# A change to a kernel

A Trainium2 kernel in raw Bass for eight cores. Each change is traced through the code before it is run; then its result is given, and at the end why.

## The inputs

From the reference program:

~~~python
kernel_name = 'mk_seq_preln_d1_jaxref_1024_4ed132'
~~~

The reference program's inputs, by name, type and shape, before any split over the cores:

~~~text
L0_attn_x: float32 [8, 2048, 1024]
L0_attn_wq: float32 [16, 64, 64]
L0_attn_wk: float32 [16, 64, 64]
L0_attn_wv: float32 [16, 64, 64]
L0_attn_w1: float32 [1024, 1024]
L0_attn_w2: float32 [1024, 1024]
L0_attn_gn_scale: float32 [1024]
L0_attn_gn_bias: float32 [1024]
L0_ffn_router_w: float32 [1024, 8]
L0_ffn_w1: float32 [8, 1024, 1024]
L0_ffn_w2: float32 [8, 1024, 1024]
L0_ffn_shared_gate_up: float32 [1024, 2048]
L0_ffn_shared_down: float32 [1024, 1024]
L0_ffn_shared_gate_w: float32 [1024, 1]
~~~

## The kernel

This version passes the check below. Parts that the changes do not touch are left out, as marked.

~~~python
import contextlib
import numpy as np
import ml_dtypes
import concourse.bass as bass
import concourse.mybir as mybir
from concourse.bass_utils import run_bass_kernel_spmd
F32 = mybir.dt.float32
BF16 = mybir.dt.bfloat16
I32 = mybir.dt.int32
AF = mybir.ActivationFunctionType
ALU = mybir.AluOpType
AXX = mybir.AxisListType.X
D = 1024
T = 2048
NH = 16
NE = 8
NT = 16
NG = 8
GT = 256
NX = 10
EPS = 1e-5
CENTER = 1024
EB = 5
CAP = 128 * EB
PAD = CAP
NSB = 256
OVC = 3
ENGINES = ("tensor", "vector", "scalar", "gpsimd", "sync")
class Tok:
    __slots__ = ("sem", "value")
    def __init__(self, sem, value):
        self.sem = sem
        self.value = value
def flat(ws):
    for w in ws:
        if w is None:
            continue
        if isinstance(w, Tok):
            yield w
        else:
            yield from flat(w)
class Prog:
    def __init__(self, nc, stack):
        self.nc = nc
        self.stack = stack
        self.main = {e: [] for e in ENGINES}
        self.rest = {e: [] for e in ENGINES}
        self.queue = self.main
        self.eng_sem = {e: self.sem("m_" + e) for e in ENGINES}
        self.count = {e: 0 for e in ENGINES}
        self.seen = {e: {} for e in ENGINES}
        self.dma_total = {}
    def sem(self, name):
        return self.stack.enter_context(self.nc.semaphore(name))
    def _waits(self, eng, ws):
        best = {}
        for w in flat(ws):
            if w.value > best.get(w.sem.name, (None, 0))[1]:
                best[w.sem.name] = (w.sem, w.value)
        out = []
        seen = self.seen[eng]
        for name, (sem, value) in best.items():
            if seen.get(name, 0) < value:
                seen[name] = value
                out.append((sem, value))
        return out
    def raw(self, eng, fn, *ws):
        need = self._waits(eng, ws)
        def go(e):
            for sem, value in need:
                e.wait_ge(sem, value)
            return fn(e)
        self.queue[eng].append(go)
    def op(self, eng, fn, *ws):
        sem = self.eng_sem[eng]
        self.count[eng] += 1
        self.raw(eng, lambda e: fn(e).then_inc(sem, 1), *ws)
        return Tok(sem, self.count[eng])
    def now(self, *engs):
        return [Tok(self.eng_sem[e], self.count[e]) for e in engs if self.count[e]]
    def dma(self, eng, sem, fn, *ws):
        total = self.dma_total.get(sem.name, 0) + 16
        self.dma_total[sem.name] = total
        self.raw(eng, lambda e: fn(e).then_inc(sem, 16), *ws)
        return Tok(sem, total)
class Banks:
    def __init__(self, banks):
        self.banks = banks
        self.toks = [None] * len(banks)
        self.i = 0
    def take(self):
        k = self.i % len(self.banks)
        self.i += 1
        tok = self.toks[k]
        assert tok != "held"
        self.toks[k] = "held"
        return k, self.banks[k], tok
    def done(self, k, tok):
        self.toks[k] = tok
def merged(*lists):
    keyed = []
    for n, steps in enumerate(lists):
        for i, s in enumerate(steps):
            keyed.append(((i + 0.5) / len(steps), n, i, s))
    keyed.sort(key=lambda x: x[:3])
    for x in keyed:
        x[3]()
def _gammas():
    lin = np.linspace(np.log(1.0 / 512.0), np.log(1.0 / 32.0), NH)
    return 1.0 - np.exp(lin)
def build():
    nc = bass.Bass("TRN2", target_bir_lowering=False)
    st = contextlib.ExitStack()
    def din(name, shape, dt=F32):
        return nc.dram_tensor(name, shape, dt, kind="ExternalInput").ap()
# ... lines 116 to 137 left out
    dout = nc.dram_tensor("out", [T + PAD, D], F32, kind="ExternalOutput").ap()
    dx2r = nc.dram_tensor("x2rd", [T + PAD, D], BF16).ap()
    dwb = nc.dram_tensor("wbd", [NE, 128, 16384], BF16).ap()
    dmeta = nc.dram_tensor("metad", [128 * NSB, 2], I32).ap()
    NPL = EB * NE + 4 * OVC * NE
    base = 16512
    END = 212832
    o = [0]
    def al(name, shape, dt, off=None):
        size = int(np.prod(shape[1:])) * (2 if dt == BF16 else 4)
        if off is None:
            off = o[0]
            o[0] += (size + 31) // 32 * 32
        return nc.alloc_sbuf_tensor_at(name, shape, dt, offset=base + off)
# ... lines 152 to 162 left out
    pos = al("pos", [128, 64], I32)
    meta = al("meta", [128, 2 * EB * NE], I32)
# ... lines 165 to 205 left out
    wdn = al("wdn_sb", [128, 8192], BF16)
    x2T = [al(f"x2T{i}", [128, 8 * GT], BF16) for i in range(2)]
    sgu = al("sgu", [128, 8 * GT], BF16)
# ... lines 209 to 218 left out
    xs = [al(f"xs{i}", [128, 1024], BF16, c1 + 2048 * i) for i in range(5)]
    c1 += 10240
    c3 = Z3 + 65536
    xst = [al("xst0", [128, 8 * CAP], BF16, c1), al("xst1", [128, 8 * CAP], BF16, c3)]
# ... lines 223 to 228 left out
    psum = [st.enter_context(nc.psum_tensor(f"P{k}", [128, 512], F32)) for k in range(8)]
    def as_bf(b):
        return b[:, :].bitcast(BF16)
# ... lines 232 to 241 left out
    s_sct = p.sem("s_sct")
    s_meta = p.sem("s_meta")
# ... lines 244 to 246 left out
    K = {}
    def load_x(t):
        K["x", t] = p.dma("sync", s_xr[t % NX], lambda e: e.dma_start(
            out=xr[t % NX][:, :], in_=dx[128 * t:128 * t + 128, :]), K.get(("out", t - NX)),
            [K[n] for n in ("abd0", "abd1", "vbd0", "vbd1")] if t >= 4 else None)
# ... lines 252 to 261 left out
    def cast_rows(dst, src):
        return lambda e: e.dma_start(out=dst[:, :].rearrange("p (k f) -> p k f", k=8),
                                     in_=src.rearrange("(k p) f -> p k f", p=128))
# ... lines 265 to 279 left out
    metad = dmeta[:, :].rearrange("(p b) c -> p b c", p=128)
    k_pad = p.dma("sync", s_w["pad"], lambda e: e.dma_start(out=metad[:, 0:NPL, :], in_=padv), k_m0)
    ex1v = ext1[:, :].rearrange("p (t c) -> p t c", c=2)
    ex2v = ext2[:, :].rearrange("p (t c) -> p t c", c=2)
    k_id = [p.op("gpsimd", lambda e, v=v: e.iota(
        v[:, :, 0:1].rearrange("p t c -> p (t c)"), pattern=[[128, 16]], base=0,
        channel_multiplier=1)) for v in (ex1v, ex2v)]
# ... lines 287 to 289 left out
        kb, bank, w = rot.take()
        def amm(e, hb_=hb_, bank=bank):
            for s in range(4):
                for o_ in range(2):
                    n = 2 * (4 * hb_ + s) + o_
                    last = e.matmul(bank[:, 128 * s + 64 * o_:128 * s + 64 * o_ + 64],
                                    wq_st[:, 128 * n:128 * n + 128],
                                    wk_st[:, 64 * n:64 * n + 64], start=True, stop=True,
                                    skip_group_check=True)
            return last
# ... lines 300 to 305 left out
    def stats(src, i, k_src):
        sv = stt[:, 12 * i:12 * i + 12]
        v = mv[:, 4 * i:4 * i + 4]
        a = [p.op("vector", lambda e, h=h: e.bn_stats(sv[:, 6 * h:6 * h + 6],
                                                     src[:, 512 * h:512 * h + 512]),
                  k_src, K.get(("mvfree", i))) for h in range(2)]
        k = p.op("vector", lambda e: e.bn_aggr(v[:, 0:2], sv), a)
        k = p.op("vector", lambda e: e.tensor_scalar(v[:, 1:2], v[:, 1:2], EPS, None, ALU.add), k)
        k = p.op("gpsimd", lambda e: e.tensor_tensor(v[:, 2:3], v[:, 1:2], mhalf[:, 0:1], ALU.pow),
                 k, k_mh)
        return k, v
    def shift(v, k):
        return p.op("vector", lambda e: e.scalar_tensor_tensor(
            v[:, 3:4], v[:, 0:1], -1.0, v[:, 2:3], ALU.mult, ALU.mult), k)
    def center():
        k = p.op("vector", lambda e: e.reduce_sum(
            wsm[:, 0:8], wv_st[:, :].rearrange("p (c f) -> p c f", c=8), axis=AXX), k_wst[3])
        k = p.op("vector", lambda e: e.tensor_scalar(
            wsm[:, 0:8], wsm[:, 0:8], 1.0 / 64, None, ALU.mult), k)
        for h in range(2):
            r = slice(64 * h, 64 * h + 64)
            k_vbd.append(p.op("vector", lambda e, h=h, r=r: e.tensor_tensor(
                v_bd[r, :].rearrange("p (c f) -> p c f", c=8)[:, :, 64 * h:64 * h + 64],
                wv_st[r, :].rearrange("p (c f) -> p c f", c=8)[:, :, 64 * h:64 * h + 64],
                wsm[r, 0:8].unsqueeze(2).broadcast_to([64, 8, 64]), ALU.subtract), k, k_z))
            K[f"vbd{h}"] = k_vbd[-1]
    def t0_steps(g):
        steps = []
        par = g % 2
        for i in range(2):
            t = 2 * g + i
            def s_a(t=t, i=i):
                if t + 2 < NT and ("x", t + 2) not in K:
                    load_x(t + 2)
                K["st1", t] = stats(xr[t % NX], t % 2, K["x", t])
            def s_b(t=t, i=i):
                k, v = K["st1", t]
                k = shift(v, k)
                K["ln1", t] = p.op("scalar", lambda e: e.activation(
                    xn[t % 4][:, :], xr[t % NX][:, :], AF.Identity, bias=v[:, 3:4], scale=v[:, 2:3]),
                    k, K.get(("U", t - 4)))
                K["mvfree", t % 2] = K["ln1", t]
            def s_c(t=t, i=i):
                kb, bank, w = rot.take()
                bv = as_bf(bank)
                def tr(e):
                    for k in range(8):
                        last = e.transpose(bv[:, 128 * k:128 * k + 128],
                                           xn[t % 4][:, 128 * k:128 * k + 128], eye[:, :])
                    return last
                k = p.op("tensor", tr, K["ln1", t], w, k_wst[0])
                K["xnt", t] = p.op("scalar", lambda e: e.copy(
                    xnt[par][:, :].rearrange("p (k s) -> p k s", k=8)[:, :, 128 * i:128 * i + 128],
                    bv.rearrange("p (k s) -> p k s", k=8)), k, K.get(("xntfree", g - 2)))
                rot.done(kb, K["xnt", t])
            steps += [s_a, s_b, s_c]
        return steps
    def t1_steps(g):
        par = g % 2
        steps = []
        xv = xnt[par]
        def kx():
            return [K["xnt", 2 * g + i] for i in range(2)]
        def q(m):
            kb, bank, w = rot.take()
            def f(e):
                for j in range(2):
                    c = 2 * m + j
                    last = e.matmul(bank[:, GT * j:GT * j + GT], a_bd[:, 128 * c:128 * c + 128],
                                    xv[:, GT * c:GT * c + GT], start=True, stop=True,
                                    skip_group_check=True)
                return last
            k = p.op("tensor", f, kx(), k_abd, w)
            K["q", g, m] = p.op("scalar", lambda e: e.copy(
                qt[:, 2 * GT * m:2 * GT * m + 2 * GT], bank[:, :]), k, K.get(("qfree", g - 1)))
            rot.done(kb, K["q", g, m])
        def gt(m):
            kb, bank, w = rot.take()
            def f(e):
                for j in range(2):
                    mm = 2 * m + j
                    for k in range(8):
                        last = e.matmul(bank[:, GT * j:GT * j + GT],
                                        w1a[:, 1024 * k + 128 * mm:1024 * k + 128 * mm + 128],
                                        xv[:, GT * k:GT * k + GT], start=(k == 0), stop=(k == 7),
                                        skip_group_check=True)
                return last
            K["gmm", g] = k = p.op("tensor", f, kx(), k_w1a, w)
            K["gate", g, m] = p.op("scalar", lambda e: e.activation(
                gate[par][:, 2 * GT * m:2 * GT * m + 2 * GT], bank[:, :], AF.Silu), k,
                K.get(("omfree", g - 2)))
            rot.done(kb, K["gate", g, m])
        def v(t, i, h):
            kb, bank, w = rot.take()
            def f(e):
                for s in range(4):
                    c = 4 * h + s
                    last = e.matmul(bank[:, 128 * s:128 * s + 128],
                                    xv[:, GT * c + 128 * i:GT * c + 128 * i + 128],
                                    v_bd[:, 128 * c:128 * c + 128], start=True, stop=True,
                                    skip_group_check=True)
                return last
            k = p.op("tensor", f, K["xnt", t], k_vbd, w)
            K["v", t, h] = p.op("vector", lambda e: e.tensor_tensor(
                vt[t % 2][:, 512 * h:512 * h + 512].rearrange("p (n f) -> p n f", f=64),
                bank[:, :].rearrange("p (n f) -> p n f", f=64),
                vtab[:, 16 * t + 8 * h:16 * t + 8 * h + 8].unsqueeze(2).broadcast_to([128, 8, 64]),
                ALU.mult), k, k_con, K.get(("I", t - 2)), K.get(("U", t - 2)))
            rot.done(kb, K["v", t, h])
        def sc(t, i, h):
            ka, bA, wa = rot.take()
            kb, bB, wb = rot.take()
            def f(e):
                for s in range(4):
                    c = 4 * h + s
                    sl = slice(GT * c + 128 * i, GT * c + 128 * i + 128)
                    e.matmul(bA[:, 128 * s:128 * s + 128], xv[0:64, sl], qt[0:64, sl],
                             start=True, stop=True, skip_group_check=True)
                    last = e.matmul(bB[:, 128 * s:128 * s + 128], xv[64:128, sl], qt[64:128, sl],
                                    start=True, stop=True, skip_group_check=True)
                return last
            k = p.op("tensor", f, K["xnt", t], [K["q", g, 2 * h + s] for s in range(2)], wa, wb)
            K["S", t] = k
            dst = pb[(2 * t + h) % 4]
            triv = tri[:, :].unsqueeze(1).broadcast_to([128, 4, 128])
            kk = []
            for n, (kn, b) in enumerate(((ka, bA), (kb, bB))):
                kk.append(p.op("vector", lambda e, n=n, b=b: e.tensor_tensor(
                    dst[:, 512 * n:512 * n + 512].rearrange("p (s f) -> p s f", s=4),
                    b[:, :].rearrange("p (s f) -> p s f", s=4), triv, ALU.mult),
                    k, k_con, K.get(("Ih", 2 * t + h - 4))))
                rot.done(kn, kk[-1])
            K["P", t, h] = kk
        def intra(t, i, h):
            kb, b, w = rot.take()
            src = pb[(2 * t + h) % 4]
            def f(e):
                if t > 0:
                    for s in range(4):
                        c = 4 * h + s
                        e.matmul(b[:, 128 * s:128 * s + 128], sbd[t % 2][:, 128 * c:128 * c + 128],
                                 qt[:, GT * c + 128 * i:GT * c + 128 * i + 128],
                                 start=(s == 0), stop=False, skip_group_check=True)
                for s in range(4):
                    c = 4 * h + s
                    e.matmul(b[0:64, 128 * s:128 * s + 128], vt[t % 2][:, 128 * c:128 * c + 64],
                             src[:, 128 * s:128 * s + 128], start=(t == 0 and s == 0),
                             stop=(s == 3), skip_group_check=True)
                    last = e.matmul(b[64:128, 128 * s:128 * s + 128],
                                    vt[t % 2][:, 128 * c + 64:128 * c + 128],
                                    src[:, 512 + 128 * s:512 + 128 * s + 128],
                                    start=(t == 0 and s == 0), stop=(s == 3), skip_group_check=True)
                return last
            k = p.op("tensor", f, K["P", t, h], K["v", t, h], w, K.get(("sbd", t)),
                     [K["q", g, 2 * h + s] for s in range(2)])
            K["Ih", 2 * t + h] = k
# ... lines 462 to 469 left out
        def upd(t, i):
            if t == NT - 1:
                K["U", t] = None
                return
            def f(e):
                for c in range(8):
                    e.matmul(psum[0][0:64, 64 * c:64 * c + 64], xn[t % 4][:, 128 * c:128 * c + 64],
                             vt[t % 2][:, 128 * c:128 * c + 64], start=(t == 0 and c == 0),
                             stop=True, skip_group_check=True)
                    last = e.matmul(psum[0][64:128, 64 * c:64 * c + 64],
                                    xn[t % 4][:, 128 * c + 64:128 * c + 128],
                                    vt[t % 2][:, 128 * c + 64:128 * c + 128],
                                    start=(t == 0 and c == 0), stop=True, skip_group_check=True)
                return last
            k = p.op("tensor", f, K["v", t, 0], K["v", t, 1], K.get(("sbd", t)), K["ln1", t])
            K["U", t] = k
            dst = sbd[(t + 1) % 2]
# ... lines 487 to 490 left out
        def gnst(t, i):
            kb, bank, w = rot.take()
            def f(e):
                for c in range(8):
                    last = e.matmul(bank[:, 2 * c:2 * c + 2], sq[t % 2][:, 128 * c:128 * c + 128],
                                    sel[:, :], start=True, stop=True, skip_group_check=True)
                return last
            k = p.op("tensor", f, [K["sq", t, h] for h in range(2)], k_con, w)
            K["gst", t] = k
            K["qfree", g] = K["xntfree", g] = k
# ... lines 501 to 504 left out
            K["rs", t] = p.op("gpsimd", lambda e: e.tensor_tensor(
                rstd[:, 32 * par + 16 * i:32 * par + 16 * i + 16], gtmp[:, 16 * i:16 * i + 16],
                mhalf[:, 0:16], ALU.pow), k, k_mh, K.get(("turn", g - 2)))
            K["rstd", g, i] = K["rs", t]
        for m in range(4):
            steps.append(lambda m=m: q(m))
        for i in range(2):
            t = 2 * g + i
            steps.append(lambda t=t, i=i: v(t, i, 0))
            steps.append(lambda t=t, i=i: sc(t, i, 0))
            steps.append(lambda t=t, i=i: v(t, i, 1))
            steps.append(lambda t=t, i=i: sc(t, i, 1))
            steps.append(lambda i=i: gt(2 * i))
            steps.append(lambda t=t, i=i: intra(t, i, 0))
            steps.append(lambda t=t, i=i: upd(t, i))
            steps.append(lambda t=t, i=i: intra(t, i, 1))
            steps.append(lambda i=i: gt(2 * i + 1))
            steps.append(lambda t=t, i=i: gnst(t, i))
        return steps
    def t2_steps(g):
        par = g % 2
        steps = []
        def turn():
            kb, bank, w = rot.take()
            bv = as_bf(bank)
            def f(e):
                for i in range(2):
                    q = 32 * par + 16 * i
                    last = e.transpose(bv[0:16, 128 * i:128 * i + 128], rstd[:, q:q + 16], eye[:, :])
                return last
            k = p.op("tensor", f, [K["rstd", g, i] for i in range(2)], w)
            K["turn", g] = k
            K["rstdt", g] = p.op("scalar", lambda e: e.copy(rstdt[:, :], bv[0:16, 0:GT]), k,
                                 K.get(("bc", g - 1)))
            rot.done(kb, K["rstdt", g])
        def bc(m):
            kb, bank, w = rot.take()
            def f(e):
                for j in range(2):
                    c = 2 * m + j
                    last = e.matmul(bank[:, GT * j:GT * j + GT], selb[:, 128 * c:128 * c + 128],
                                    rstdt[:, :], start=True, stop=True, skip_group_check=True)
                return last
            kp = p.op("tensor", f, K["rstdt", g], k_con, w)
            K["bc", g] = kp
            for j in range(2):
                c = 2 * m + j
                k = p.op("vector", lambda e, c=c, j=j: e.scalar_tensor_tensor(
                    ub[:, :], ret[par][:, GT * c:GT * c + GT], gns[:, c:c + 1],
                    bank[:, GT * j:GT * j + GT], ALU.mult, ALU.mult), kp,
                    [K["ret", 2 * g + i, c // 4] for i in range(2)], K.get("u"))
                K["u"] = K["om", g, c] = p.op("vector", lambda e, c=c: e.scalar_tensor_tensor(
# ... lines 557 to 560 left out
        def om(t, i, h):
            kb, bank, w = rot.take()
            def f(e):
                for k in range(8):
                    last = e.matmul(bank[:, :], gate[par][:, GT * k + 128 * i:GT * k + 128 * i + 128],
                                    w2a[:, 1024 * k + 512 * h:1024 * k + 512 * h + 512],
                                    start=(k == 0), stop=(k == 7))
                return last
            k = p.op("tensor", f, [K["om", g, c] for c in range(8)], K["w2a"], w)
            K["omfree", g] = k
            x = xr[t % NX]
# ... lines 572 to 575 left out
        def ln2a(t):
            K["st2", t] = stats(xr[t % NX], 2 + t % 2, [K["x1", t, 0], K["x1", t, 1]])
        def ln2b(t):
            k, v = K["st2", t]
            k = shift(v, k)
            K["ln2", t] = p.op("scalar", lambda e: e.activation(
                x2t_[t % 2][:, :], xr[t % NX][:, :], AF.Identity, bias=v[:, 3:4], scale=v[:, 2:3]),
                k, K.get(("x2o", t - 2)), K.get(("x2tr", t - 2)))
            K["mvfree", 2 + t % 2] = K["ln2", t]
            K["x2o", t] = p.dma("sync", s_x2o[t % 2], lambda e: e.dma_start(
                out=dx2r[128 * t:128 * t + 128, :], in_=x2t_[t % 2][:, :]), K["ln2", t])
        def tr2(t, i):
            kb, bank, w = rot.take()
            bv = as_bf(bank)
            def tr(e):
                for k in range(8):
                    last = e.transpose(bv[:, 128 * k:128 * k + 128],
                                       x2t_[t % 2][:, 128 * k:128 * k + 128], eye[:, :])
                return last
            k = p.op("tensor", tr, K["ln2", t], w)
            K["x2tr", t] = k
            K["x2T", t] = p.op("scalar", lambda e: e.copy(
# ... lines 598 to 600 left out
        def rt(t, i):
            kb, bank, w = rot.take()
            def f(e):
                for k in range(8):
                    last = e.matmul(bank[:, 0:9], x2T[par][:, GT * k + 128 * i:GT * k + 128 * i + 128],
                                    rout[:, 9 * k:9 * k + 9], start=(k == 0), stop=(k == 7))
                return last
            k = p.op("tensor", f, K["x2T", t], k_rout, w)
            K["lg", t] = p.op("vector", lambda e: e.tensor_copy(
                lg[:, 9 * t:9 * t + 9], bank[:, 0:9]), k)
            rot.done(kb, K["lg", t])
        steps += [lambda: None, turn]
        for m in range(4):
            steps.append(lambda m=m: bc(m))
        t = 2 * g
        steps += [lambda: om(t, 0, 0), lambda: om(t, 0, 1), lambda: ln2a(t),
                  lambda: om(t + 1, 1, 0), lambda: ln2b(t), lambda: om(t + 1, 1, 1),
                  lambda: ln2a(t + 1), lambda: tr2(t, 0), lambda: ln2b(t + 1),
                  lambda: rt(t, 0), lambda: tr2(t + 1, 1), lambda: rt(t + 1, 1)]
        return steps
    lg3 = lg[:, :].rearrange("p (t c) -> p t c", c=9)
    def r_steps(g):
        S = []
        def vec(fn, *ws):
            K["r"] = p.op("vector", fn, K.get("r"), *ws)
            return K["r"]
        def b2(x):
            return x[:, 0:2].unsqueeze(2).broadcast_to([128, 2, 8])
        def v3(x):
            return x[:, :].rearrange("p (t c) -> p t c", c=8)
        tk = [K["lg", 2 * g + i] for i in range(2)]
        l2_ = lg3[:, 2 * g:2 * g + 2, 0:8]
        d_, ex, o1, o2, tm, rk = R16
        mx, c1_, m2, c2_, sm, tp = R2
        rank8, basT, gapT = (rcon[:, 16 * i:16 * i + 16] for i in range(3))
        w1v = ex1v.bitcast(F32)[:, 2 * g:2 * g + 2, 1:2].rearrange("p t c -> p (t c)")
        w2v = ex2v.bitcast(F32)[:, 2 * g:2 * g + 2, 1:2].rearrange("p t c -> p (t c)")
        def first():
            vec(lambda e: e.tensor_reduce(mx[:, :], l2_, AXX, ALU.max), tk, k_con)
            vec(lambda e: e.tensor_tensor(v3(d_), l2_, b2(mx), ALU.subtract))
            K["th"] = p.op("scalar", lambda e: e.activation(ex[:, :], d_[:, :], AF.Tanh, scale=0.5), K["r"])
            K["th2"] = p.op("scalar", lambda e: e.activation(
                th2[:, :], lg3[:, 2 * g:2 * g + 2, 8:9].rearrange("p t c -> p (t c)"), AF.Tanh, scale=0.5),
                tk, K.get("sigd"))
        def choose():
            vec(lambda e: e.scalar_tensor_tensor(o1[:, :], d_[:, :], 0.0, rank8, ALU.is_ge, ALU.mult))
            vec(lambda e: e.tensor_reduce(c1_[:, :], v3(o1), AXX, ALU.max))
            vec(lambda e: e.tensor_tensor(v3(o1), v3(o1), b2(c1_), ALU.is_equal))
            vec(lambda e: e.scalar_tensor_tensor(tm[:, :], o1[:, :], -1e30, d_[:, :], ALU.mult, ALU.add))
            vec(lambda e: e.tensor_reduce(m2[:, :], v3(tm), AXX, ALU.max))
        def choose2():
            vec(lambda e: e.tensor_tensor(v3(o2), v3(tm), b2(m2), ALU.is_equal))
            vec(lambda e: e.tensor_tensor(o2[:, :], o2[:, :], rank8, ALU.mult))
            vec(lambda e: e.tensor_reduce(c2_[:, :], v3(o2), AXX, ALU.max))
            vec(lambda e: e.tensor_tensor(v3(o2), v3(o2), b2(c2_), ALU.is_equal))
            K["selm"] = vec(lambda e: e.tensor_tensor(selm[:, :], o1[:, :], o2[:, :], ALU.add),
                            K.get("cnt"))
        def count():
            kb, bank, w = rot.take()
            def f(e):
                e.matmul(bank[:, 0:16], stri[:, :], selm[:, :], start=True, stop=True,
                         skip_group_check=True)
                return e.matmul(bank[:, 16:32], ones[:, :], selm[:, :], start=True, stop=True,
                                skip_group_check=True)
            K["cnt"] = k = p.op("tensor", f, K["selm"], w, k_con)
            vec(lambda e: e.tensor_copy(pre_[:, :], bank[:, 0:32]), k)
            rot.done(kb, K["r"])
        def weights():
            vec(lambda e: e.tensor_scalar(tm[:, :], ex[:, :], -1.0, 1.0, ALU.mult, ALU.add), K["th"])
            vec(lambda e: e.reciprocal(tm[:, :], tm[:, :]))
            vec(lambda e: e.scalar_tensor_tensor(ex[:, :], ex[:, :], 1.0, tm[:, :], ALU.add, ALU.mult))
            vec(lambda e: e.tensor_reduce(sm[:, :], v3(ex), AXX, ALU.add))
            vec(lambda e: e.reciprocal(sm[:, :], sm[:, :]))
            K["sig", g] = K["sigd"] = p.op("vector", lambda e: e.tensor_scalar(
                sig[:, 2 * g:2 * g + 2], th2[:, :], 0.5, 0.5, ALU.mult, ALU.add), K["th2"])
        def weights2():
            vec(lambda e: e.tensor_copy(w1v, sm[:, :]), k_id)
            vec(lambda e: e.tensor_tensor(tm[:, :], ex[:, :], o2[:, :], ALU.mult))
            vec(lambda e: e.tensor_reduce(tp[:, :], v3(tm), AXX, ALU.add))
            vec(lambda e: e.tensor_tensor(w2v, tp[:, :], sm[:, :], ALU.mult), k_id)
        def ranks():
            vec(lambda e: e.tensor_tensor(rk[:, 0:8], pre_[:, 0:8], carry[:, :], ALU.add), k_cy)
            vec(lambda e: e.tensor_tensor(carry[:, :], carry[:, :], pre_[:, 16:24], ALU.add))
            vec(lambda e: e.tensor_tensor(rk[:, 8:16], pre_[:, 8:16], carry[:, :], ALU.add))
            vec(lambda e: e.tensor_tensor(carry[:, :], carry[:, :], pre_[:, 24:32], ALU.add))
            vec(lambda e: e.scalar_tensor_tensor(tm[:, :], rk[:, :], float(CAP), gapT, ALU.is_ge, ALU.mult))
        def places():
            vec(lambda e: e.tensor_tensor(rk[:, :], rk[:, :], basT, ALU.add))
            vec(lambda e: e.tensor_tensor(rk[:, :], rk[:, :], tm[:, :], ALU.add))
            vec(lambda e: e.tensor_tensor(tm[:, :], rk[:, :], o1[:, :], ALU.mult))
            vec(lambda e: e.tensor_reduce(pf[:, 0:2], v3(tm), AXX, ALU.add))
            vec(lambda e: e.tensor_tensor(tm[:, :], rk[:, :], o2[:, :], ALU.mult))
            vec(lambda e: e.tensor_reduce(pf[:, 2:4], v3(tm), AXX, ALU.add))
        def rows():
            pg = pos[:, 4 * g:4 * g + 4]
            vec(lambda e: e.tensor_copy(ni[:, :], pf[:, :]))
            vec(lambda e: e.tensor_scalar(pg, ni[:, :], 127, 8, ALU.bitwise_and, ALU.logical_shift_left))
            vec(lambda e: e.tensor_scalar(ni[:, :], ni[:, :], 7, None, ALU.logical_shift_right))
            K["pos", g] = vec(lambda e: e.tensor_tensor(pg, pg, ni[:, :], ALU.bitwise_or))
        def scatter(c, i):
            t = 2 * g + i
            ext = (ext1, ext2)[c]
            n = 4 * g + 2 * c + i
            K["sct"] = p.dma("gpsimd", s_sct, lambda e: e.indirect_dma_start(
                out=dmeta[:, :], out_offset=bass.IndirectOffsetOnAxis(ap=pos[:, n:n + 1], axis=0),
                in_=ext[:, 2 * t:2 * t + 2], in_offset=None), K["pos", g], k_id, k_pad)
        S += [first, choose, choose2, weights, weights2, count, ranks, places, rows]
        S += [lambda c=c, i=i: scatter(c, i) for c in range(2) for i in range(2)]
        return S
    def b_steps(g):
        b = g % 2
        steps = []
        def gu(m):
            k1, bG, w1 = rot.take()
            k2, bU, w2 = rot.take()
            def f(bank, col):
                def go(e):
                    for j in range(2):
                        a = col + 128 * (2 * m + j)
                        for k in range(8):
                            last = e.matmul(bank[:, GT * j:GT * j + GT],
                                            wgu[:, 2048 * k + a:2048 * k + a + 128],
                                            x2T[b][:, GT * k:GT * k + GT], start=(k == 0), stop=(k == 7),
                                            skip_group_check=True)
                    return last
                return go
            kg = p.op("tensor", f(bG, 0), K["wgu"], [K["x2T", 2 * g + i] for i in range(2)], w1)
            ks = p.op("scalar", lambda e: e.activation(sgs[:, :], bG[:, :], AF.Silu), kg, K.get("sg"))
            rot.done(k1, ks)
            ku = p.op("tensor", f(bU, 1024), w2)
            K["gu", g] = ku
            k = p.op("vector", lambda e: e.tensor_tensor(
                sgu[:, 2 * GT * m:2 * GT * m + 2 * GT], bU[:, :], sgs[:, :], ALU.mult), ku, ks,
                K.get(("dn", g - 1)))
            rot.done(k2, k)
            K["sg"] = k
            K["sgu", g, m] = k
        def dn(t, i, h):
            kb, bank, w = rot.take()
            def f(e):
                for k in range(8):
                    last = e.matmul(bank[:, :], sgu[:, GT * k + 128 * i:GT * k + 128 * i + 128],
                                    wdn[:, 1024 * k + 512 * h:1024 * k + 512 * h + 512],
                                    start=(k == 0), stop=(k == 7))
                return last
            k = p.op("tensor", f, [K["sgu", g, x] for x in range(4)], K["wdn"], w)
            K["dn", g] = k
            x = xr[t % NX]
            K["b", t, h] = p.op("vector", lambda e: e.scalar_tensor_tensor(
                x[:, 512 * h:512 * h + 512], bank[:, :], sig[:, t:t + 1],
                x[:, 512 * h:512 * h + 512], ALU.mult, ALU.add), k, K["sig", g], K["ln2", t])
            rot.done(kb, K["b", t, h])
            if h == 1:
                K["out", t] = p.dma("sync", s_out[t % NX], lambda e: e.dma_start(
                    out=dout[128 * t:128 * t + 128, :], in_=x[:, :]), K["b", t, 0], K["b", t, 1])
        for m in range(4):
            steps.append(lambda m=m: gu(m))
        for i in range(2):
            for h in range(2):
                steps.append(lambda i=i, h=h: dn(2 * g + i, i, h))
        return steps
    k_cast = {}
    def cast_step(e_, w_, q):
        src = (dwe1, dwe2)[w_]
        def f():
            a = 8192 * w_ + 2048 * q
            k_cast[e_] = p.dma("gpsimd", s_cast[e_], lambda e: e.dma_start(
                out=dwb[e_, :, a:a + 2048].rearrange("p (k f) -> p k f", k=2),
                in_=src[e_, 256 * q:256 * q + 256, :].rearrange("(k p) f -> p k f", p=128)))
        return f
    casts = [cast_step(e_, w_, q) for e_ in range(1, NE) for w_ in range(2) for q in range(4)]
    t00 = t0_steps(0)
    t00.insert(1, center)
    for f in t00:
        f()
    for s in range(NG):
        lists = [t1_steps(s)]
        if s == 0:
            K["w2a"] = p.dma("gpsimd", s_w["w2a"], cast_rows(w2a, dw2a[:, :]))
            K["wgu"] = p.dma("gpsimd", s_w["wgu"], cast_rows(wgu, dwgu[:, :]))
            K["wdn"] = p.dma("gpsimd", s_w["wdn"], cast_rows(wdn, dwdn[:, :]), k_abd, k_vbd)
        if s >= 1:
            lists.append(t2_steps(s - 1))
        if s >= 2:
            lists.append(b_steps(s - 2))
            lists.append(r_steps(s - 2))
        if s >= 1:
            lists.append(casts[8 * (s - 1):8 * s])
        if s + 1 < NG:
            lists.append(t0_steps(s + 1))
        merged(*lists)
    end_1 = p.now("tensor", "vector", "scalar", "gpsimd")
    k_ew = {}
    def ew_load(e_, q, n, *ws):
        w_, k0, kn = 2 * q // n, 16 * q // n % 8, 16 // n
        src = (dwe1, dwe2)[w_]
        a = 8192 * w_ + 1024 * k0
        k_ew[e_, w_] = p.dma("gpsimd", s_ew[2 * e_ + w_], lambda e: e.dma_start(
            out=ew[e_ % 4][:, a:a + 1024 * kn].rearrange("p (k f) -> p k f", k=kn),
            in_=src[e_, 128 * k0:128 * k0 + 128 * kn, :].rearrange("(k p) f -> p k f", p=128)), *ws)
    def ew_ready(e_, *ws):
        for w_ in range(2):
            k_ew[e_, w_] = p.dma("sync", s_ew[2 * e_ + w_], lambda e, w_=w_: e.dma_start(
                out=ew[e_ % 4][:, 8192 * w_:8192 * w_ + 8192], in_=dwb[e_, :, 8192 * w_:8192 * w_ + 8192]),
                k_cast[e_], *ws)
    for q in range(4):
        ew_load(0, q, 4, end_1)
    merged(t2_steps(NG - 1), b_steps(NG - 2), r_steps(NG - 2))
    end_2 = [p.now("tensor", "vector", "scalar"), K["x2o", NT - 1], K["x2o", NT - 2]]
    ew_ready(1, end_2)
    rl = r_steps(NG - 1)
    bl = b_steps(NG - 1)
    merged(rl[:9], bl[:4])
    merged(rl[9:], bl[4:])
    vecf = K["r"]
    k = p.op("vector", lambda e: e.tensor_reduce(flag[:, :], carry[:, :], AXX, ALU.max), vecf)
    K["nov"] = p.op("vector", lambda e: e.tensor_scalar(
        nov[:, :], flag[:, :], float(CAP + 1), None, ALU.is_ge), k)
    end_b = [p.now("tensor", "vector", "scalar"), [K["out", NT - 1 - i] for i in range(NX)]]
    k_out = end_b[1]
    k_meta = p.dma("sync", s_meta, lambda e: e.dma_start(
        out=meta[:, :].rearrange("p (b c) -> p b c", c=2), in_=metad[:, 0:EB * NE, :]), K["sct"])
    metaf = meta[:, :].bitcast(F32)
    def gather(e_, i):
        b = EB * e_ + i
        K["xs", e_, i] = p.dma("gpsimd", s_xs[i], lambda e: e.indirect_dma_start(
            out=xs[i][:, :], out_offset=None, in_=dx2r[:, :],
            in_offset=bass.IndirectOffsetOnAxis(ap=meta[:, 2 * b:2 * b + 1], axis=0)),
            k_meta, k_pre, end_1, end_2, K.get(("xtr", e_ - 1, i)))
    def flip(e_, i):
        kb, bank, w = rot.take()
        bv = as_bf(bank)
        def f(e):
            for k in range(8):
                last = e.transpose(bv[:, 128 * k:128 * k + 128], xs[i][:, 128 * k:128 * k + 128], eye[:, :])
            return last
        k = p.op("tensor", f, K["xs", e_, i], w)
        K["xtr", e_, i] = k
        K["xst", e_, i] = p.op("vector", lambda e: e.tensor_copy(
            xst[e_ % 2][:, :].rearrange("p (k s) -> p k s", k=8)[:, :, 128 * i:128 * i + 128],
            bv.rearrange("p (k s) -> p k s", k=8)), k, K.get(("L1", e_ - 2)),
            end_1 if e_ % 2 == 0 else end_b)
        rot.done(kb, K["xst", e_, i])
    HC = CAP // 2
    def l1(e_, c, f_):
        kb, bank, w = rot.take()
        def f(e):
            for k in range(8):
                last = e.matmul(bank[:, 0:HC], ew[e_ % 4][:, 1024 * k + 128 * f_:1024 * k + 128 * f_ + 128],
                                xst[e_ % 2][:, CAP * k + HC * c:CAP * k + HC * c + HC],
                                start=(k == 0), stop=(k == 7))
            return last
        k = p.op("tensor", f, [K["xst", e_, i] for i in range(EB)], k_ew[e_, 0], w)
        K["L1", e_] = k
        K["h", e_, c] = p.op("scalar", lambda e: e.activation(
            hT[e_ % 2][:, CAP * f_ + HC * c:CAP * f_ + HC * c + HC], bank[:, 0:HC], AF.Silu), k,
            K.get(("L2", e_ - 2)), end_b)
        rot.done(kb, K["h", e_, c])
    def l2(e_, i):
        n = EB * e_ + i
        ky = []
        for h in range(2):
            kb, bank, w = rot.take()
            def f(e, h=h, bank=bank):
                for k in range(8):
                    last = e.matmul(bank[:, :], hT[e_ % 2][:, CAP * k + 128 * i:CAP * k + 128 * i + 128],
                                    ew[e_ % 4][:, 8192 + 1024 * k + 512 * h:8192 + 1024 * k + 512 * h + 512],
                                    start=(k == 0), stop=(k == 7))
                return last
            k = p.op("tensor", f, K["h", e_, (128 * i + 127) // HC], k_ew[e_, 1], w)
            K["L2", e_] = k
            y = p.op("scalar", lambda e, h=h, bank=bank: e.mul(
                yb[n % 4][:, 512 * h:512 * h + 512], bank[:, :], metaf[:, 2 * n + 1:2 * n + 2]), k,
                K.get(("acc", n - 4)), end_2, end_b)
            rot.done(kb, y)
            ky.append(y)
        K["acc", n] = p.dma("gpsimd", s_acc[n % 4], lambda e: e.indirect_dma_start(
            out=dout[:, :], out_offset=bass.IndirectOffsetOnAxis(ap=meta[:, 2 * n:2 * n + 1], axis=0),
            in_=yb[n % 4][:, :], in_offset=None, compute_op=ALU.add), ky, k_out,
            [K["acc", EB * e_ - 1 - q] for q in range(4)] if e_ else None)
    for i in range(EB):
        gather(0, i)
    for i in range(EB):
        flip(0, i)
        gather(1, i)
    for q in (2, 3):
        ew_ready(q, end_b)
    for e_ in range(NE):
        if 1 <= e_ and e_ + 3 < NE:
            ew_ready(e_ + 3, K["L2", e_ - 1])
        for c in range(2):
            for f_ in range(8):
                l1(e_, c, f_)
                m = 8 * c + f_
                if e_ + 1 < NE and m % 3 == 2:
                    flip(e_ + 1, m // 3)
        for i in range(EB):
            l2(e_, i)
            if e_ + 2 < NE:
                gather(e_ + 2, i)
    k_acc = [K["acc", EB * NE - 1 - q] for q in range(4)]
    p.raw("gpsimd", lambda e: e.nop(), k_acc, k_out)
    for eng in ("tensor", "vector", "scalar"):
        p.raw(eng, lambda e: e.nop(), K["nov"])
    p.raw("sync", lambda e: e.nop(), K["nov"], end_b, [K[n, e_] for n in ("L1", "L2") for e_ in (NE - 2, NE - 1)])
    p.queue = p.rest
    k_om = p.dma("sync", s_meta, lambda e: e.dma_start(
        out=ovm[:, :].rearrange("p (b c) -> p b c", c=2), in_=metad[:, EB * NE:NPL, :]), k_acc)
    ovf = ovm[:, :].bitcast(F32)
    last = None
    for e_ in range(NE):
        for w_, src in enumerate((dwe1, dwe2)):
            kw = p.dma("gpsimd", s_ovw, lambda e, e_=e_, w_=w_, src=src: e.dma_start(
                out=ew[0][:, 8192 * w_:8192 * w_ + 8192].rearrange("p (k f) -> p k f", k=8),
                in_=src[e_, :, :].rearrange("(k p) f -> p k f", p=128)), last, K["L2", NE - 1])
        for c in range(OVC):
            n0 = 4 * (OVC * e_ + c)
            kf = []
            for i in range(4):
                n = n0 + i
                kx = p.dma("gpsimd", s_xs[i], lambda e, n=n, i=i: e.indirect_dma_start(
                    out=xs[i][:, :], out_offset=None, in_=dx2r[:, :],
                    in_offset=bass.IndirectOffsetOnAxis(ap=ovm[:, 2 * n:2 * n + 1], axis=0)), last, k_om)
                kb, bank, w = rot.take()
                bv = as_bf(bank)
                def fl(e, i=i, bv=bv):
                    for q in range(8):
                        m = e.transpose(bv[:, 128 * q:128 * q + 128], xs[i][:, 128 * q:128 * q + 128],
                                        eye[:, :])
                    return m
                k = p.op("tensor", fl, kx, w)
                kf.append(p.op("vector", lambda e, i=i, bv=bv: e.tensor_copy(
                    xst[0][:, 0:4096].rearrange("p (k s) -> p k s", k=8)[:, :, 128 * i:128 * i + 128],
                    bv.rearrange("p (k s) -> p k s", k=8)), k, K.get("ovl1")))
                rot.done(kb, kf[-1])
            kh = []
            for f_ in range(8):
                kb, bank, w = rot.take()
                def f1(e, f_=f_, bank=bank):
                    for q in range(8):
                        m = e.matmul(bank[:, :], ew[0][:, 1024 * q + 128 * f_:1024 * q + 128 * f_ + 128],
                                     xst[0][:, 512 * q:512 * q + 512], start=(q == 0), stop=(q == 7))
                    return m
                K["ovl1"] = k = p.op("tensor", f1, kf, kw, w)
                kh.append(p.op("scalar", lambda e, f_=f_, bank=bank: e.activation(
                    hT[0][:, 512 * f_:512 * f_ + 512], bank[:, :], AF.Silu), k, K.get("ovl2")))
                rot.done(kb, kh[-1])
            done = []
            for i in range(4):
                n = n0 + i
                ky = []
                for h in range(2):
                    kb, bank, w = rot.take()
                    def f2(e, i=i, h=h, bank=bank):
                        for q in range(8):
                            m = e.matmul(bank[:, :], hT[0][:, 512 * q + 128 * i:512 * q + 128 * i + 128],
                                         ew[0][:, 8192 + 1024 * q + 512 * h:8192 + 1024 * q + 512 * h + 512],
                                         start=(q == 0), stop=(q == 7))
                        return m
                    K["ovl2"] = k = p.op("tensor", f2, kh, w)
                    ky.append(p.op("scalar", lambda e, i=i, h=h, n=n, bank=bank: e.mul(
                        yb[i][:, 512 * h:512 * h + 512], bank[:, :], ovf[:, 2 * n + 1:2 * n + 2]), k,
                        k_acc, last, k_om))
                    rot.done(kb, ky[-1])
                done.append(p.dma("gpsimd", s_acc[i], lambda e, i=i, n=n: e.indirect_dma_start(
                    out=dout[:, :], out_offset=bass.IndirectOffsetOnAxis(ap=ovm[:, 2 * n:2 * n + 1], axis=0),
                    in_=yb[i][:, :], in_offset=None, compute_op=ALU.add), ky, done))
            last = [done, K["ovl1"], K["ovl2"]]
    p.raw("gpsimd", lambda e: e.nop(), last)
    with nc.Block() as block:
        def body(eng):
            def go(e):
                for f in p.main[eng]:
                    f(e)
                if p.rest[eng]:
                    with e.If(e.value_load(nov[0:1, 0:1]) > 0):
                        for f in p.rest[eng]:
                            f(e)
            return go
        block.tensor(body("tensor"))
        block.vector(body("vector"))
        block.scalar(body("scalar"))
        block.gpsimd(body("gpsimd"))
        block.sync(body("sync"))
    st.close()
    return nc
def _host_prep(inputs):
# ... lines 988 to 1010 left out
    for t in range(NT):
        vtab[:, t, :] = np.exp(-(128 * t + p - CENTER)[:, None] * lgam[None, :])
    etab = EPS * vtab ** 2
    tri = (p[None, :] >= p[:, None]).astype(np.float32)
    stri = (p[None, :] > p[:, None]).astype(np.float32)
    rcon = np.zeros((128, 48), np.float32)
    e8 = np.arange(8)
    rcon[:, 0:16] = np.tile(8.0 - e8, 2)[None, :]
    rcon[:, 16:32] = np.tile(CAP * e8, 2)[None, :]
    rcon[:, 32:48] = np.tile(CAP * (NE - 1) + (512 * OVC - CAP) * e8, 2)[None, :]
    rout = np.concatenate([np.asarray(inputs["L0_ffn_router_w"]),
                           np.asarray(inputs["L0_ffn_shared_gate_w"])], axis=1)
    return {
# ... lines 1024 to 1029 left out
        "we1": f32(inputs["L0_ffn_w1"]), "we2": f32(inputs["L0_ffn_w2"]),
        "wgu": f32(inputs["L0_ffn_shared_gate_up"]), "wdn": f32(inputs["L0_ffn_shared_down"]),
        "eye": bf(np.eye(128)), "tri": bf(tri), "stri": bf(stri), "ones": bf(np.ones((128, 128))),
        "sel": bf(sel), "selb": bf(selb.reshape(16, -1)),
# ... lines 1034 to 1050 left out
~~~

## The check

Each version is built for the chip and then run in the instruction-level simulator with its race detector on. The run must end, and the outputs must be finite and agree with the reference within bounds. A version can fail by a data race, a semaphore race, a deadlock, NaN or inf, wrong values, a read of memory that it has not written, or a refusal by the build. The simulator fills memory that was never written with NaN and refuses most reads of bytes that still belong to an earlier tile.

## Change 1, to the kernel above

~~~diff
--- before.py
+++ after.py
@@ -707,7 +707,7 @@
         S += [first, choose, choose2, weights, weights2, count, ranks, places, rows]
         S += [lambda c=c, i=i: scatter(c, i) for c in range(2) for i in range(2)]
         return S
-    def b_steps(g):
+    def b_steps(g, apart=False):
         b = g % 2
         steps = []
         def gu(m):
@@ -735,7 +735,8 @@
             rot.done(k2, k)
             K["sg"] = k
             K["sgu", g, m] = k
-        def dn(t, i, h):
+        held = {}
+        def dn_mm(i, h):
             kb, bank, w = rot.take()
             def f(e):
                 for k in range(8):
@@ -743,8 +744,11 @@
                                     wdn[:, 1024 * k + 512 * h:1024 * k + 512 * h + 512],
                                     start=(k == 0), stop=(k == 7))
                 return last
-            k = p.op("tensor", f, [K["sgu", g, x] for x in range(4)], K["wdn"], w)
-            K["dn", g] = k
+            K["dn", g] = p.op("tensor", f, [K["sgu", g, x] for x in range(4)], K["wdn"], w)
+            held[i, h] = kb, bank, K["dn", g]
+        def dn_add(i, h):
+            kb, bank, k = held[i, h]
+            t = 2 * g + i
             x = xr[t % NX]
             K["b", t, h] = p.op("vector", lambda e: e.scalar_tensor_tensor(
                 x[:, 512 * h:512 * h + 512], bank[:, :], sig[:, t:t + 1],
@@ -755,9 +759,13 @@
                     out=dout[128 * t:128 * t + 128, :], in_=x[:, :]), K["b", t, 0], K["b", t, 1])
         for m in range(4):
             steps.append(lambda m=m: gu(m))
+        if apart:
+            for fn in (dn_mm, dn_add):
+                steps += [lambda i=i, h=h, fn=fn: fn(i, h) for i in range(2) for h in range(2)]
+            return steps
         for i in range(2):
             for h in range(2):
-                steps.append(lambda i=i, h=h: dn(2 * g + i, i, h))
+                steps.append(lambda i=i, h=h: (dn_mm(i, h), dn_add(i, h)))
         return steps
     k_cast = {}
     def cast_step(e_, w_, q):
@@ -805,21 +813,34 @@
                 k_cast[e_], *ws)
     for q in range(4):
         ew_load(0, q, 4, end_1)
-    merged(t2_steps(NG - 1), b_steps(NG - 2), r_steps(NG - 2))
+    (_, turn, bc0, bc1, bc2, bc3, om00, om01, ln2a0, om10, ln2b0, om11, ln2a1, tr20, ln2b1, rt0,
+     tr21, rt1) = t2_steps(NG - 1)
+    gu60, gu61, gu62, gu63, *dn6 = b_steps(NG - 2, True)
+    gu70, gu71, gu72, gu73, *dn7 = b_steps(NG - 1)
+    first6, choose6, choose26, weights6, weights26, count6, ranks6, places6, rows6, *sct6 = r_steps(NG - 2)
+    for f in (first6, choose6, gu60, choose26, turn, bc0, bc1, bc2, bc3, gu61, gu62, om00, om01,
+              weights6, count6, om10, ln2a0, om11, ln2b0, ln2a1, gu63, tr20, ln2b1, ranks6, rt0, tr21,
+              places6, dn6[0], rows6, weights26, dn6[4], rt1):
+        f()
+    for f in sct6:
+        f()
     end_2 = [p.now("tensor", "vector", "scalar"), K["x2o", NT - 1], K["x2o", NT - 2]]
-    ew_ready(1, end_2)
-    rl = r_steps(NG - 1)
-    bl = b_steps(NG - 1)
-    merged(rl[:9], bl[:4])
-    merged(rl[9:], bl[4:])
+    first7, choose7, choose27, weights7, weights27, count7, ranks7, places7, rows7, *sct7 = r_steps(NG - 1)
+    for f in (first7, choose7, choose27, dn6[1], dn6[2], weights7, count7, ranks7, places7, rows7,
+              weights27):
+        f()
+    for f in sct7:
+        f()
+    k_meta = p.dma("sync", s_meta, lambda e: e.dma_start(
+        out=meta[:, :].rearrange("p (b c) -> p b c", c=2), in_=metad[:, 0:EB * NE, :]), K["sct"])
     vecf = K["r"]
+    for f in (dn6[3], *dn6[5:], gu70, gu71, gu72, gu73, *dn7):
+        f()
     k = p.op("vector", lambda e: e.tensor_reduce(flag[:, :], carry[:, :], AXX, ALU.max), vecf)
     K["nov"] = p.op("vector", lambda e: e.tensor_scalar(
         nov[:, :], flag[:, :], float(CAP + 1), None, ALU.is_ge), k)
     end_b = [p.now("tensor", "vector", "scalar"), [K["out", NT - 1 - i] for i in range(NX)]]
     k_out = end_b[1]
-    k_meta = p.dma("sync", s_meta, lambda e: e.dma_start(
-        out=meta[:, :].rearrange("p (b c) -> p b c", c=2), in_=metad[:, 0:EB * NE, :]), K["sct"])
     metaf = meta[:, :].bitcast(F32)
     def gather(e_, i):
         b = EB * e_ + i
@@ -850,7 +871,8 @@
                                 xst[e_ % 2][:, CAP * k + HC * c:CAP * k + HC * c + HC],
                                 start=(k == 0), stop=(k == 7))
             return last
-        k = p.op("tensor", f, [K["xst", e_, i] for i in range(EB)], k_ew[e_, 0], w)
+        k = p.op("tensor", f, [K["xst", e_, i] for i in range(HC * c // 128, (HC * c + HC - 1) // 128 + 1)],
+                 k_ew[e_, 0], w)
         K["L1", e_] = k
         K["h", e_, c] = p.op("scalar", lambda e: e.activation(
             hT[e_ % 2][:, CAP * f_ + HC * c:CAP * f_ + HC * c + HC], bank[:, 0:HC], AF.Silu), k,
@@ -880,11 +902,11 @@
             [K["acc", EB * e_ - 1 - q] for q in range(4)] if e_ else None)
     for i in range(EB):
         gather(0, i)
-    for i in range(EB):
+    ew_ready(1, end_2, K["xs", 0, EB - 1])
+    for i in range((EB + 1) // 2):
         flip(0, i)
         gather(1, i)
-    for q in (2, 3):
-        ew_ready(q, end_b)
+    ew_ready(2, end_b, K["xs", 1, (EB + 1) // 2 - 1])
     for e_ in range(NE):
         if 1 <= e_ and e_ + 3 < NE:
             ew_ready(e_ + 3, K["L2", e_ - 1])
@@ -892,12 +914,19 @@
             for f_ in range(8):
                 l1(e_, c, f_)
                 m = 8 * c + f_
-                if e_ + 1 < NE and m % 3 == 2:
-                    flip(e_ + 1, m // 3)
+                if e_ == 0 and m in (1, 3):
+                    i = EB // 2 + (m + 1) // 2
+                    flip(0, i)
+                    gather(1, i)
+                    if i == EB - 1:
+                        ew_ready(3, K["xs", 1, i])
+                n = (m - 6) // 2 if e_ == 0 else m // 3
+                if e_ + 1 < NE and (m >= 6 and m % 2 == 1 if e_ == 0 else m % 3 == 2):
+                    flip(e_ + 1, n)
+                    if e_ + 2 < NE:
+                        gather(e_ + 2, n)
         for i in range(EB):
             l2(e_, i)
-            if e_ + 2 < NE:
-                gather(e_ + 2, i)
     k_acc = [K["acc", EB * NE - 1 - q] for q in range(4)]
     p.raw("gpsimd", lambda e: e.nop(), k_acc, k_out)
     for eng in ("tensor", "vector", "scalar"):
~~~

### Trace

1. The hunks, in order.
 - `b_steps(g, apart=False)`, with `dn` split into `dn_mm` (tensor, takes a bank, stores it in `held`) and `dn_add` (vector, `xr`, frees the bank, output DMA). `apart` lists four `dn_mm`, then four `dn_add`.
 - The tail's `merged` calls become hand-written orders for groups 6 and 7. They touch `rot` banks, `tm`, `ex`, `sm`, `o2`, `ext1`, `ext2`, `pos`, `s_sct`, `sgu` and `xr`. `weights26` and `weights27` now follow `rows6` and `rows7`.
 - `end_2` is now taken before `dn6[1]`, `dn6[2]` and `dn6[3]`; `k_meta` moves up, to just after `sct7`.
 - `l1` waits on part of the `xst` blocks.
 - `ew_ready(1)`, (2) and (3) move, and 1 to 3 gain waits on gathers.
 - Flips 3 and 4 of expert 0, gathers 3 and 4 of expert 1 and the gathers of `e_+2` move inside the `l1` loop.

2. Unpacking. `t2_steps` returns `[lambda: None, turn]`, four `bc` and twelve more, 18 in all. The target has `_`, `turn`, `bc0` to `bc3` and twelve names, also 18. The order of the twelve matches: om, om, ln2a, om, ln2b, om, ln2a, tr2, ln2b, rt, tr2, rt. `r_steps` gives nine names plus four scatters. `b_steps(6, True)` gives four `gu` and eight `dn6`: 0 to 3 are matmuls, 4 to 7 are adds. Every index used exists, and each of the eight runs once: 0, 4, 1, 2, 3, 5, 6, 7.

3. Could a held bank trip `assert tok != "held"`? The order is `dn6[0]` take, `dn6[4]` done, then `rt1`. Later `dn6[1]`, `dn6[2]`, `count7` and `dn6[3]` are four consecutive takes; `count7` frees its own, and `dn6[5]` to `dn6[7]` free the other three before `gu70` takes two. The construction of `rot` is not printed, so its size is unknown; four consecutive slots need only four banks. `sc` plus other steps already use two at once. Nothing printed shows a repeat while held.

4. `sgu` reuse: `gu70` waits on `K.get(("dn", g - 1))`, that is `K["dn", 6]`, whose last writer in emission order is `dn6[3]`, just before. Tensor matmuls complete in program order, so its token covers `dn6[0]` to `dn6[2]`. `dn_add` for group 6 waits on `K["sig", 6]`, set by `weights6` before `dn6[4]`; `weights7` writes columns 14 and 15 of `sig`, not 12 and 13. This holds.

5. Scratch in the routing chain. `weights` overwrites `tm`, which `choose2` has already read. `ranks` writes `tm`, `places` reads it and then reuses it, and nothing of `weights` falls between those two. `weights2` now runs after `rows` and needs `ex`, `o2`, `sm`, `tm` and `tp`. `ex` and `sm` were last written by `weights`; `o2` by `choose2`; `places` only reads `o2`. `first7` overwrites `ex` through `K["th"]`, which waits on a `K["r"]` later than `weights26`. The values that `weights2` computes are right.

6. Who orders the outputs of `weights2` with their readers? `weights2` writes `w1v` and `w2v`, which are views of `ext1` and `ext2` (`ex1v.bitcast(F32)[:, 2 * g:2 * g + 2, 1:2]`). The reader is `scatter`: `in_=ext[:, 2 * t:2 * t + 2]`, with waits `K["pos", g], k_id, k_pad`. `K["pos", g]` is the token of the last vector op in `rows`.
 Before the change `weights2` came ahead of `count`, `ranks`, `places` and `rows`. Each `vec` waits on `K["r"]`, so the `pos` token implied all four `weights2` ops through the chain. No wait names `weights2` itself.
 Now, for group 6, the emission is `rows6, weights26, dn6[4], rt1`, then `sct6`. If `rows6` ends at vector count N, then `weights26` has counts N+1 to N+4, the writes to `ext1` at N+1 and to `ext2` at N+4. `scatter(0, 0)` waits for `m_vector` to reach N only. Its DMA reads `ext1` columns 24 and 25 (t = 12), and column 25 is what count N+1 writes.

7. Does something else on the gpsimd queue make it wait past N? `_waits` adds only the listed tokens. The gpsimd instructions around are the `pow` ops of `stats` (from `ln2a0` and `ln2a1`), both emitted before `ranks6` and waiting on earlier vector counts. `dn6[4]` puts its output DMA nowhere (h is 0), and `rt1` is tensor and vector. No gpsimd entry between `rows6` and `sct6` exists. `k_id` is gpsimd's own iota and `k_pad` is a sync DMA. Nothing reaches N+1. Being emitted later in Python does not order two engines: the Trainium skill's overview says that engines run in parallel and synchronize only through semaphores.
 The finding: four scatters of group 6 read `ext` with no order against the `weights26` writes.

8. The same for group 7: `rows7, weights27`, then `sct7` with `K["pos", 7]`. No gpsimd work lies between. The scatter reads columns 28 to 31 of both tables, whose odd columns `weights27` writes after the awaited count. Each later scatter of the group awaits the same token. `k_meta` awaits `K["sct"]`, so it carries whatever the scatters took, but that is downstream.

9. Briefly, the rest. `HC` is 320: c = 0 awaits blocks 0 to 2, c = 1 awaits 2 to 4, exactly the columns 0 to 319 and 320 to 639 read. Expert 0: flips 3 and 4 come at m = 1 and 3, before m = 8 reads them; flips of expert 1 at m = 7, 9, 11, 13, 15 give n = 0 to 4. For later experts m = 2, 5, 8, 11, 14 give 0 to 4. `gather(e_+2, n)` awaits `K["xtr", e_+1, n]`, set by the flip before it. Every wait is on something emitted earlier, so no cycle forms.

10. `end_2` now precedes `dn6[1]` to `dn6[3]`, which still read `wdn` and `sgu`. Whether `ew[1]`, the `yb` buffers or `xs` overlap those is in the left-out layout lines, so no finding rests on that.

11. Weighing: steps 6 to 8 stand on printed lines alone and hold on every schedule, since no semaphore path joins `weights2` to the scatters. In time the scatter may read weights that are not yet written, or only in part, which could also give wrong values, but the race detector should report the unordered `ext` write and DMA read first. The expectation is a data race at the group 6 scatters.

Verdict before the run: it fails with a data race (chance of passing: 4 in 100).

### Result

The version failed with a data race.

~~~text
RaceCondition: Single-core race (core 0)
READ(ext1_52) without proper synchronization with prior op WRITE(ext1_52) which is DVE instruction #773, but this READ is only synchronized with DVE instructions through #772. The current op is SDMA packets on SWDGE queue 0 (qPoolDynamic) engines 0,1,2,3,4,5,6,7,8,9,10,11,12,13,14,15 (#89 on engine 0).
Prior Instruction I-12214 : DVE TensorCopy out=[dt.float32@ext1_52_set+25:[[32, 128], [2, 2]]] in=[dt.float32@r2_4_69_set:[[2, 128], [1, 2]]]  update:S[m_vector]++1
Current Instruction I-14735 :  PL DMACopy out=[dt.int32@metad_set:[[2, 32768], [1, 2]]] in=[dt.int32@ext1_52_set+24:[[32, 128], [1, 2]], dt.int32@pos_54_set+24:[[64, 128], [1, 1]], R[Pool_last_index]] queue=qPoolDynamic mode=Copy oob_is_err=True cce_op=AluOpType.bypass single_packet=False ant_dge_precooked=False  update:S[s_sct]+=16
~~~

## Trying a fix

Step 6 found this fault: DVE #773 is its count N+1, the write of `ext1` column 25, while the scatter waits only through #772, the `pos` token. The repair tried gives `scatter` the last `weights2` token; the shared function also mends `ext2` and group 7, step 8.

~~~diff
--- before.py
+++ after.py
@@ -678,5 +678,5 @@
             vec(lambda e: e.tensor_tensor(tm[:, :], ex[:, :], o2[:, :], ALU.mult))
             vec(lambda e: e.tensor_reduce(tp[:, :], v3(tm), AXX, ALU.add))
-            vec(lambda e: e.tensor_tensor(w2v, tp[:, :], sm[:, :], ALU.mult), k_id)
+            K["wts", g] = vec(lambda e: e.tensor_tensor(w2v, tp[:, :], sm[:, :], ALU.mult), k_id)
         def ranks():
             vec(lambda e: e.tensor_tensor(rk[:, 0:8], pre_[:, 0:8], carry[:, :], ALU.add), k_cy)
@@ -704,5 +704,5 @@
             K["sct"] = p.dma("gpsimd", s_sct, lambda e: e.indirect_dma_start(
                 out=dmeta[:, :], out_offset=bass.IndirectOffsetOnAxis(ap=pos[:, n:n + 1], axis=0),
-                in_=ext[:, 2 * t:2 * t + 2], in_offset=None), K["pos", g], k_id, k_pad)
+                in_=ext[:, 2 * t:2 * t + 2], in_offset=None), K["pos", g], K["wts", g], k_id, k_pad)
         S += [first, choose, choose2, weights, weights2, count, ranks, places, rows]
         S += [lambda c=c, i=i: scatter(c, i) for c in range(2) for i in range(2)]
~~~

The new token is count N+4, which covers the writes of both `w1v` and `w2v`. It is always recorded before the scatters are emitted, and `_waits` keeps the larger of the two vector counts. No vector op of `weights2` waits on a scatter, so no cycle appears. The remaining risk is a race that this one hid in the moved gathers or `ew_ready` calls over the left-out layout; the printed waits around them look complete. Chance of passing: 86 in 100.

The patched version passed the check.

The run confirms that waiting on the `w2v` token removes the race in both late groups, and no fault hidden behind it showed; the patched version was not run on a chip. The patch cures the fault. It gives up only the overlap of the scatters with `weights26` and `weights27`. The two `ext1` scatters of each late group needed only the first `weights2` op, the write of `w1v`, so they now wait for three ops more than they must. For groups 0 to 5 the `pos` count is the larger, so nothing changes. Putting `weights26` and `weights27` back ahead of `rows6` and `rows7` would be another place to mend.

## Why change 1 failed

The deciding rule comes from code and message: a wait covers only ops up to its counted value. In the passing kernel the scatter's waits were the same, but `S` kept `weights2` ahead of `rows`, and each `vec` waits on `K["r"]`, so the `pos` token covered both table writes.

A chip could be harmed too: the Trainium skill's architecture overview says that engines synchronize only through semaphores, so a scatter can send a weight column that is not yet written (not run).

The trace in hindsight. Steps 6 and 7 decided it, with the right pair of write and read.

Step 8 named the same fault in group 7. The message shows only group 6; the patched version's wait, keyed by `g`, covers both.

Two doubts rested on left-out lines: the size of `rot` in step 3 and the buffer overlap after the earlier `end_2` in step 10. The patched version keeps both pieces of code and the simulator raised no objection; that says nothing about a chip.

To carry over. When a change moves a step later in a chain of ops on one engine, list the readers on other queues that waited only on a later token of that chain. Check that the token they await still comes after the moved writes, or that another of their waits covers those writes.
